# A change to a kernel

A Trainium2 kernel in raw Bass. Each change is traced through the code before it is run; then its result is given, and at the end why.

## The inputs

The reference program's inputs, by name, type and shape:

~~~text
x: float32 [32, 56, 128]
ctx_1024: float32 [32, 1500, 128]
L0_attn_Wq: float32 [128, 128]
L0_attn_Wk: float32 [128, 128]
L0_attn_Wv: float32 [128, 128]
L0_attn_Wa: float32 [128, 16]
L0_attn_Wg: float32 [128, 128]
L0_attn_Wo: float32 [128, 128]
L0_attn_A_log: float32 [16]
L0_attn_dt_bias: float32 [16]
L0_attn_rms_w: float32 [8]
L0_xattn_Wq: float32 [128, 128]
L0_xattn_bq: float32 [128]
L0_xattn_Wk: float32 [128, 128]
L0_xattn_bk: float32 [128]
L0_xattn_Wv: float32 [128, 128]
L0_xattn_bv: float32 [128]
L0_ffn_Wr: float32 [8, 128]
L0_ffn_Wg: float32 [8, 512, 128]
L0_ffn_Wu: float32 [8, 512, 128]
L0_ffn_Wd: float32 [8, 128, 512]
L1_attn_wq: float32 [128, 128]
L1_attn_wk: float32 [128, 128]
L1_attn_wv: float32 [128, 128]
L1_attn_wo: float32 [128, 128]
L1_xattn_Wq: float32 [128, 128]
L1_xattn_bq: float32 [128]
L1_xattn_Wk: float32 [128, 128]
L1_xattn_bk: float32 [128]
L1_xattn_Wv: float32 [128, 128]
L1_xattn_bv: float32 [128]
L1_xattn_Wo: float32 [128, 128]
L1_xattn_bo: float32 [128]
L1_ffn_router_w: float32 [128, 8]
L1_ffn_w1: float32 [8, 128, 512]
L1_ffn_b1: float32 [8, 512]
L1_ffn_w2: float32 [8, 512, 128]
L1_ffn_b2: float32 [8, 128]
L1_ffn_sw1: float32 [128, 512]
L1_ffn_sb1: float32 [512]
L1_ffn_sw2: float32 [512, 128]
L1_ffn_sb2: float32 [128]
~~~

## The kernel

This version passes the check below. Parts that the changes do not touch are left out, as marked.

~~~python
from contextlib import ExitStack
import numpy as np
import concourse.bass as bass
from concourse import mybir
F32 = mybir.dt.float32
F32R = mybir.dt.float32r
ALU = mybir.AluOpType
ACT = mybir.ActivationFunctionType
AX_X = mybir.AxisListType.X
B, L, D = 32, 56, 128
NT = B * L
S = 1500
# ... lines 13 to 17 left out
ST, SW = 12, S // 12
SB = 500
E, F = 8, 512
FT = F // 128
TT = NT // 128
CAPACITY = min(max(4, -(-2 * 5 * NT // (4 * E))), NT)
SLOTS = E * CAPACITY
XW = D + 2
EPS_LN = 1e-5
EPS32 = float(np.finfo(np.float32).eps)
# ... lines 28 to 30 left out
def constants():
    p = np.arange(128)
    out = {}
    out["ident"] = np.eye(128)
    out["mean"] = np.full((128, 128), 1.0 / D)
    out["centre"] = np.eye(128) - 1.0 / D
    out["head_sum"] = (p[:, None] // DH == p[None] // DH) * 1.0
    out["head_mean"] = out["head_sum"] / DH
    out["ones"] = np.ones((128, 128))
# ... lines 40 to 42 left out
    out["head_in_pair"] = ((p[:, None] > L + 4) & (p[:, None] < L + 5 + 2 * H) & ((p[:, None] - L - 5) % H == np.arange(H)[None])) * 1.0
    rows = ((p[None] % 64 == p[:, None]) & (p[:, None] < L)) * 1.0
    rows[L:L + 2, 0:L] = rows[L + 2:L + 4, 64:64 + L] = -1.0
    rows[L + 4, L:64] = rows[L + 4, 64 + L:128] = 1.0
    out["row_of"] = rows
    i = np.arange(L)
    real = (p % 64 < L)[:, None]
    out["hide"] = np.where(i[None] <= p[:, None] % 64, 0.0, HIDE)
    out["hide_later"] = np.where((p[:, None] <= i[None]) | (p[:, None] > L + 4), 0.0, HIDE)
    out["diag"] = (real & (p[:, None] % 64 == i[None])) * 1.0
    out["head_of"] = (p[:, None] // DH == np.arange(H)[None]) * 1.0
    out["head_in_group"] = (p[:, None] % 32 // DH == np.arange(HG)[None]) * 1.0
    pos = np.arange(L, dtype=np.float32)
    freqs = (1.0 / np.float32(10000.0) ** (np.arange(0, DH, 2, dtype=np.float32) / np.float32(DH))).astype(np.float32)
    ang = pos[:, None] * freqs[None]
    out["cos"] = np.tile(np.repeat(np.cos(ang), 2, axis=1).T, (H, 1))
    out["sin"] = np.tile(np.repeat(np.sin(ang), 2, axis=1).T, (H, 1))
    out["rank"] = np.tile(float(E) - np.arange(E), (128, 1))
    nine = p % 32
    out["head_of_three"] = ((nine[:, None] // 9 == np.arange(3)[None]) & (nine[:, None] < 27)) * 1.0
    of = np.where(nine < 27, nine // 9, 0)
# ... lines 64 to 71 stand in the diff
    for k, a in out.items():
        at[k] = (n, a.shape[1])
        parts.append(a.astype(np.float32))
        n += a.shape[1]
    return np.concatenate(parts, axis=1), at
def spread(ap, axis, n):
    ap = ap.unsqueeze(axis)
    shape = list(ap.shape)
    shape[axis] = n
    return ap.broadcast_to(shape)
# ... lines 82 to 84 left out
    def __init__(self, sem, per=1, credit=2):
        self.sem, self.per, self.credit = sem, per, credit
    def inc(self, instruction):
        instruction.then_inc(self.sem, 1)
    def wait(self, engine, slot, k=None):
# ... lines 90 to 94 left out
def rolled(engine, n, slot, lag=None, slot2=None):
# ... lines 96 to 135 left out
        g.nc.tensor.matmul(g.bank(bank)[:, 0:CW], g.c["ident"], g.consts[:, 0:CW], start=True, stop=True)
class Back:
    def __init__(self, g, tag, project, bias=None):
        self.g, self.project, self.bias = g, project, bias
        self.projected, self.added = (g.semaphore(f"{tag}_{n}") for n in ("back", "back_added"))
    def on_pe(self, c, bank):
        g, nc = self.g, self.g.nc
        for n, (weight, source) in enumerate(self.project):
# ... lines 144 to 154 left out
class Normal:
    def __init__(self, g, ctx, tag, project=(), bias=None, split=False, early=0):
# ... lines 157 to 162 left out
    def on_pe(self, pe, then=None):
# ... lines 164 to 171 left out
        def back(c):
# ... lines 173 to 204 left out
    def on_dve(self, dve):
# ... lines 206 to 215 left out
        for c in range(CH):
            dve.wait_ge(self.rooted, c + 1)
            v.tensor_tensor(chunk(g.xn, c), g.bank(c)[:, 0:CW], chunk(self.sd, c), ALU.mult).then_inc(self.normed, 1)
# ... lines 219 to 226 left out
def begin(g):
    nc = g.nc
    with ExitStack() as ctx:
        sem = lambda n: g.semaphore(f"n1_{n}")
# ... lines 231 to 290 left out
        def _(dve):
# ... lines 292 to 294 left out
            nc.vector.memset(g.ps[:, 0:7, :], 0.0).then_inc(filled, 1)
            dve.wait_ge(warmed, 1)
            nc.vector.memset(g.bank(7), 0.0).then_inc(filled, 1)
            for c in range(CH):
                dve.wait_ge(rooted, c + 1)
                nc.vector.tensor_tensor(chunk(g.xn, c), g.bank(c)[:, 0:CW], chunk(sd, c), ALU.mult).then_inc(normed, 1)
            dve.wait_ge(normed, CH)
def retention(g, ahead):
    nc, c_ = g.nc, g.c
    with ExitStack() as ctx:
        sem = lambda n: g.semaphore(f"ret_{n}")
        sb = lambda n, s, t=F32: ctx.enter_context(nc.sbuf_tensor(f"ret_{n}", s, t))
# ... lines 307 to 316 left out
        limited, logged, cleared = sem("limited"), sem("logged"), sem("cleared")
# ... lines 318 to 327 left out
        def load_rows(sp, p):
            for k in range(2):
                source = g.sums_dram[p, :, 64 * k:64 * k + L]
                sp.dma_start(hid[p % 3][L + 2 * k:L + 2 * k + 2].bitcast(F32), source.rearrange("(l h) i -> l h i", l=2)).then_inc(rows_in[p % 3], 16)
        with nc.Block() as block:
# ... lines 333 to 340 left out
            def _(pe):
# ... lines 342 to 366 left out
                nc.tensor.matmul(g.bank(2)[:, 0:PAIRS * H], c_["until"], decay[:].rearrange("p a h -> p (a h)"), start=True, stop=True).then_inc(sums_out, 1)
# ... lines 368 to 379 left out
                    mm = nc.tensor.transpose(g.bank(7)[:, n * 128:n * 128 + 128], parts[:, 4 * n:4 * n + 4].rearrange("p a l h -> p (a l h)").bitcast(F32), c_["ident"])
# ... lines 381 to 383 left out
            def _(pool):
                for u in range(2):
                    nc.gpsimd.memset(vm[u][:], 0.0).then_inc(cleared, 1)
                nc.gpsimd.tensor_copy(rows_to[:], spread(c_["row_of"], 1, PAIRS)).then_inc(cleared, 1)
                for w in range(3):
                    nc.gpsimd.tensor_tensor(hid[w][:], spread(c_["hide_later"], 1, H), spread(c_["head_in_pair"], 2, L), ALU.add).then_inc(cleared, 1)
                pool.wait_ge(cleared, 6)
            @block.scalar
            def _(act):
                def square(c):
                    act.wait_ge(projected, c + 1)
                    bank = 2 * (c % 3)
                    nc.scalar.activation(sq[:, :, c * CW:(c + 1) * CW], g.ps[:, bank:bank + 2, 0:CW], ACT.Square).then_inc(squared, 1)
# ... lines 397 to 428 left out
            def _(dve):
                dve.wait_ge(a_done, 1)
                z_in = g.bank(7)[:, 0:PAIRS * H].rearrange("p (a h) -> p a h", h=H)
                nc.vector.tensor_tensor(t0[:], z_in, spread(g.w["dt_bias"][:], 1, PAIRS), ALU.add).then_inc(v_step, 1)
# ... lines 433 to 435 left out
                nc.vector.tensor_tensor(t0[:], t0[:], spread(g.w["A_log"][:], 1, PAIRS), ALU.mult).then_inc(v_step, 1)
                def limit(c):
                    dve.wait_ge(summed, c + 1)
                    nc.vector.tensor_scalar(sq[:, :, c * CW:(c + 1) * CW], g.ps[:, 6:8, 0:CW], 1e-24, None, ALU.max).then_inc(limited, 1)
                limit(0)
                for c in range(CH):
# ... lines 442 to 444 left out
                    if c == CH - 1:
                        dve.wait_ge(sums_split, 1)
                        nc.vector.scalar_tensor_tensor(out=parts[:, :, 1, :], in0=g.bank(2)[:, 0:PAIRS * H].rearrange("p (a h) -> p a h", h=H), scalar=-1.0,
                                                       in1=parts[:, :, 0, :].bitcast(F32), op0=ALU.mult, op1=ALU.subtract).then_inc(sums_split, 1)
                    dve.wait_ge(rooted, c + 1)
                    nc.vector.tensor_tensor(chunk(qt, c), g.bank(bank)[:, 0:CW], chunk(sq[:, 0, :], c), ALU.mult)
                    nc.vector.tensor_tensor(chunk(kt, c), g.bank(bank + 1)[:, 0:CW], chunk(sq[:, 1, :], c), ALU.mult).then_inc(scaled, 1)
# ... lines 452 to 554 left out
        with nc.Block() as block:
# ... lines 556 to 560 left out
            def _(pe):
# ... lines 562 to 564 left out
                for c in range(CH):
                    pe.wait_ge(squared2, c + 1)
                    nc.tensor.matmul(g.bank(4 + c)[:, 0:CW], c_["head_mean"], chunk(sq1, c), start=True, stop=True).then_inc(meaned, 1)
# ... lines 568 to 583 left out
            def _(dve):
                dve.wait_ge(g.late_in, 16 * (len(g.small) - len(EARLY)))
                for name in ("q", "k"):
                    plain, turned = (g.w[f"Rw{name}{t}"][:].rearrange("p (a two) -> p a two", two=2) for t in "TS")
                    nc.vector.tensor_scalar(turned[:, :, 0], plain[:, :, 1], -1.0, None, ALU.mult).then_inc(turned_in, 1)
                    nc.vector.tensor_copy(turned[:, :, 1], plain[:, :, 0]).then_inc(turned_in, 1)
                dve.wait_ge(turned_in, 4)
                for c in range(CH):
                    dve.wait_ge(squared2, c + 1)
                    dve.wait_ge(gated, c + 1)
                    nc.vector.scalar_tensor_tensor(out=chunk(ot, c), in0=chunk(ot, c), scalar=g.w["rms_w"][:, 0:1], in1=chunk(gt, c),
                                                   op0=ALU.mult, op1=ALU.mult).then_inc(gmul, 1)
                for c in range(CH):
                    dve.wait_ge(rooted2, c + 1)
                    dve.wait_ge(gmul, c + 1)
                    nc.vector.tensor_tensor(chunk(g.xn, c), chunk(ot, c), chunk(sq2, c), ALU.mult).then_inc(normed2, 1)
                dve.wait_ge(normed2, CH)
class ContextAhead:
    def __init__(self, g, ctx):
        sb = lambda n, s: ctx.enter_context(g.nc.sbuf_tensor(f"ctx_{n}", s, F32))
# ... lines 604 to 608 left out
    def load(self, sp, p, w):
        for k in range(2):
            for a, b in ((0, 112), (112, SW)):
                source = self.g.d["ctx"][p * 2 + k].rearrange("(p t) d -> p t d", t=ST)
                sp.dma_start(self.cx[w][k][a:b], source[a:b]).then_inc(self.loaded[w], 16)
# ... lines 614 to 620 left out
def context_attention(g, ahead):
    nc, c_ = g.nc, g.c
    scale = 1.0 / float(np.float32(D) ** 0.5)
    with ExitStack() as ctx:
        sem = lambda n: g.semaphore(f"ctx_{n}")
        flow = lambda n, per=1: Flow(sem(n), per)
        sb = lambda n, s, t=F32: ctx.enter_context(nc.sbuf_tensor(f"ctx_{n}", s, t))
# ... lines 628 to 678 left out
                    z_turned.inc(nc.tensor.transpose(g.bank(7)[:, TURN], z[:], c_["ident"]))
# ... lines 680 to 819 left out
class Ahead:
    def __init__(self, g, ctx, tag, n, fetch):
        nc = g.nc
        sem = lambda name: g.semaphore(f"{tag}_{name}")
        sb = lambda name, s, t=F32: ctx.enter_context(nc.sbuf_tensor(f"{tag}_{name}", s, t))
# ... lines 825 to 831 left out
    def load(self, sp, e, u):
        self.w_low.wait(sp, e - 2)
        for k in range(self.n):
            to, source = self.fetch(self.raw[u], e, k)
            sp.dma_start(to, source).then_inc(self.loaded[u], 16)
# ... lines 837 to 844 left out
class Choice:
# ... lines 846 to 848 left out
        sb = lambda n, *s: ctx.enter_context(nc.sbuf_tensor(f"{tag}_{n}", [128, *s], F32))
# ... lines 850 to 852 left out
        self.row, self.total, self.by_expert = sb("row", 8, TT), sb("total", E), sb("by_expert", E, TT)
# ... lines 854 to 858 left out
    def on_pe_logits(self, bank, first=0, last=TT):
# ... lines 860 to 871 left out
    def on_pe_turn(self, pe, bank):
        pe.wait_ge(self.ready, 1)
        self.g.nc.tensor.transpose(bank[0:E * TT, 0:128], self.by_expert[:].rearrange("p e t -> p (e t)"), self.g.c["ident"]).then_inc(self.turned, 1)
    def on_act_copy(self, act, bank):
        act.wait_ge(self.turned, 1)
        self.g.nc.scalar.copy(self.ct[:], bank[0:E * TT, 0:128]).then_inc(self.copied, 1)
# ... lines 878 to 881 left out
    def step(self, dve, instruction):
        self.steps += 1
        instruction.then_inc(self.stepped, 1)
        dve.wait_ge(self.stepped, self.steps)
    def wide(self, r):
        return spread(self.row[:, r, :], 2, E)
    def keep_logits(self, dve, bank):
        v = self.g.nc.vector
        dve.wait_ge(self.logits_out, 1)
        v.tensor_copy(self.logits[:].rearrange("p t e -> p (t e)"), bank[:, 0:TT * E]).then_inc(self.logits_kept, 1)
        dve.wait_ge(self.logits_kept, 1)
        self.step(dve, v.tensor_reduce(self.row[:, 0, :], self.logits[:], AX_X, ALU.max))
        v.tensor_tensor(self.tmp[:], self.logits[:], self.wide(0), ALU.subtract).then_inc(self.centred, 1)
# ... lines 895 to 921 left out
    def picked_both(self, dve):
        self.g.nc.vector.tensor_copy(self.row[:, 6, :], self.row[:, 3, :]).then_inc(self.picked, 1)
# ... lines 924 to 931 left out
    def running_counts(self, dve, parts):
        v = self.g.nc.vector
        for k in parts:
            n, a, b = 1 << k, self.scan[k % 2], self.scan[1 - k % 2]
            v.tensor_copy(b[:, :, 0:n], a[:, :, 0:n]).then_inc(self.stepped, 1)
            v.tensor_tensor(b[:, :, n:TT], a[:, :, n:TT], a[:, :, 0:TT - n], ALU.add).then_inc(self.stepped, 1)
# ... lines 938 to 951 left out
    def weights(self, dve, op):
# ... lines 953 to 956 left out
        v.tensor_tensor(self.by_expert[:].rearrange("p e t -> p t e"), self.w1[:], self.wide(5), ALU.mult).then_inc(self.ready, 1)
def experts_relu(g, ahead):
    nc = g.nc
    UN = CH * FT
    LAG = 3
    with ExitStack() as ctx:
        sem = lambda n: g.semaphore(f"ffn_{n}")
        flow = lambda n, per=1: Flow(sem(n), per)
        sb = lambda n, s, t=F32: ctx.enter_context(nc.sbuf_tensor(f"ffn_{n}", s, t))
# ... lines 966 to 968 left out
        ow = [sb(f"ow{u}", [128, CW]) for u in range(2)]
        weights = [sem(f"weights{u}") for u in range(2)]
        norm, pick = Normal(g, ctx, "n3", [(g.w["XWv"][:], g.xn)], g.w["Xbv"][:, 0:1], split=True), Choice(g, ctx, "top0", g.w["FWrT"][:])
# ... lines 972 to 977 left out
        later = lambda e: not isinstance(e, int) or e > 0
        back = lambda e, j, n: (e, j + 1 - n) if j >= n else (e - 1, UN + j + 1 - n)
        with nc.Block() as block:
            @block.sync
            def _(sp):
                def slot(e, u, h):
# ... lines 984 to 988 left out
                    sp.dma_start(cb[u][:], spread(g.ct_dram[e], 0, 128)).then_inc(weights[u], 16)
# ... lines 990 to 993 left out
            def _(pool):
# ... lines 995 to 998 left out
                def remainder(e, j):
                    high.wait(pool, e, j + 1)
                    down_out.wait(pool, *back(e, j, 4))
# ... lines 1002 to 1005 left out
                def slot(e, u, h):
                    for j in range(UN):
                        if later(e):
                            made.wait(pool, e, j + 1)
                            down_out.wait(pool, *back(e, j, 4))
# ... lines 1011 to 1031 left out
            def _(pe):
# ... lines 1033 to 1038 left out
                def down(e, u, j):
# ... lines 1040 to 1043 left out
                    if f == 0:
                        weighted.wait(pe, e - 1, c + 1)
                        if c == CH - 1:
                            pe.wait_ge(pick.copied, 1)
# ... lines 1048 to 1051 left out
                def slot(e, u, h):
                    for j in range(UN):
# ... lines 1054 to 1057 left out
                        made.wait(pe, *back(e, j, 2))
                        if not later(e):
# ... lines 1060 to 1066 left out
                            if j == 7:
                                pe.wait_ge(pick.logits_kept, 1)
# ... lines 1069 to 1082 left out
            def _(act):
                give(act, rectified)
                norm.on_act(act)
                def round_up(e, j):
                    made.wait(act, e, j + 1)
                    down_out.wait(act, *back(e, j, 4))
                    high.inc(nc.scalar.copy(hh[:, j % 4, :], hf[:, j % 4, :]))
                def slot(e, u, h):
                    for j in range(UN):
# ... lines 1092 to 1097 left out
                        made.wait(act, *back(e, j, 2))
# ... lines 1099 to 1105 left out
            def _(dve):
# ... lines 1107 to 1109 left out
                def remainder(e, j):
                    high.wait(dve, e, j + 1)
                    down_out.wait(dve, *back(e, j, 4))
# ... lines 1113 to 1138 left out
                def slot(e, u, h):
                    for j in range(UN):
                        low.wait(dve, *back(e, j, 4))
                        rectified.wait(dve, e, j + 1)
                        made.inc(v.tensor_tensor(hf[:, j % 4, :], rg[:, j % 2, :], g.bank(5 + 2 * (j % 2))[:, 0:CW], ALU.mult))
# ... lines 1144 to 1162 left out
def experts0(g):
    with ExitStack() as ctx:
        def fetch(raw, e, k):
            source = g.d[("FWgT", "FWuT", "FWdT")[k]][e]
            if k < 2:
                return raw[:, k, :], source
            return raw[:, k, :].rearrange("p (f d) -> p f d", d=D), source.rearrange("(f p) d -> p f d", p=128)
        ahead = Ahead(g, ctx, "ffn", 3, fetch)
        experts_relu(g, ahead)
def causal_attention(g):
    nc, c_ = g.nc, g.c
    scale = DH ** -0.5
    with ExitStack() as ctx:
        sem = lambda n: g.semaphore(f"rot_{n}")
        flow = lambda n, per=1: Flow(sem(n), per, 4 if n in ("centred", "divided") else 2)
        sb = lambda n, s, t=F32: ctx.enter_context(nc.sbuf_tensor(f"rot_{n}", s, t))
        qt, va = sb("qt", [128, NT]), sb("va", [128, B, D])
        kt, ot = sb("kt", [128, NT]), g.xn
        turned = [sb(f"turned{u}", [128, 2, CW]) for u in range(2)]
        norm = Normal(g, ctx, "n4")
# ... lines 1183 to 1188 stand in the diff
        with nc.Block() as block:
            @block.tensor
            def _(pe):
# ... lines 1192 to 1208 left out
                                if b % 4 == 3:
                                    mm.then_inc(v_made, 1)
                pe.wait_ge(v_kept, 5)
# ... lines 1212 to 1225 stand in the diff
                    nc.gpsimd.memset(vm[u][:], 0.0).then_inc(laid, 1)
                for u in range(2):
                    nc.gpsimd.memset(pp[u][:], 0.0).then_inc(laid, 1)
# ... lines 1229 to 1244 left out
            def _(dve):
                norm.on_dve(dve)
                n = 0
                for c in range(CH):
                    for to in (qt[:], kt[:]):
# ... lines 1250 to 1252 left out
                        wide = lambda a: a.rearrange("p (b i) -> p b i", i=L)
                        by = lambda name: spread(c_[name], 1, CW // L)
                        nc.vector.tensor_tensor(wide(turned[n % 2][:, 0, :]), wide(g.bank(2 * (n % 2))[:, 0:CW]), by("cos"), ALU.mult)
                        nc.vector.tensor_tensor(wide(turned[n % 2][:, 1, :]), wide(g.bank(2 * (n % 2) + 1)[:, 0:CW]), by("sin"), ALU.mult).then_inc(half, 1)
# ... lines 1257 to 1385 left out
def head_attention(g):
    nc, c_ = g.nc, g.c
# ... lines 1388 to 1395 left out
    with ExitStack() as ctx:
        sem = lambda n: g.semaphore(f"hat_{n}")
        flow = lambda n, per=1: Flow(sem(n), per)
        sb = lambda n, s, t=F32: ctx.enter_context(nc.sbuf_tensor(f"hat_{n}", s, t))
# ... lines 1400 to 1409 left out
        om, on, rc = sb("om", [128, 3, L]), sb("on", [128, 2, L]), sb("rc", [128, 2 * L])
# ... lines 1411 to 1420 left out
        filled, biased, bias_out, cleared = (
            sem(n) for n in ("filled", "biased", "bias_out", "cleared"))
        obias = g.obias
# ... lines 1424 to 1430 left out
        with nc.Block() as block:
# ... lines 1432 to 1460 left out
            def _(pe):
# ... lines 1462 to 1522 left out
                def slot(p, u, h, keys, maxima, sums):
                    for i in range(IT):
# ... lines 1525 to 1531 left out
                        if sums and i == 0:
                            if isinstance(p, int) and p == 2:
                                pe.wait_ge(cleared, 3)
# ... lines 1535 to 1673 left out
            def _(dve):
                v = nc.vector
                dve.wait_ge(bias_out, 1)
                v.tensor_tensor(obias[:], g.bank(0)[:, 0:1], g.w["Hbo"][:], ALU.add).then_inc(biased, 1)
                norm.on_dve(dve)
                for u in range(2):
                    v.memset(vs[u][:, :, :, DH:V9], 1.0).then_inc(cleared, 1)
                dve.wait_ge(norm.logged, CH)
                v.memset(g.bank(PV), 1.0).then_inc(cleared, 1)
# ... lines 1683 to 1689 left out
                def pick(q):
# ... lines 1691 to 1704 left out
                def slot(p, u, h, keys, maxima, sums):
# ... lines 1706 to 1723 left out
                    if maxima:
# ... lines 1725 to 1730 left out
                        if isinstance(q, int) and q <= 1:
                            dve.wait_ge(cleared, 3)
                            dve.wait_ge(filled, 4)
                        shifted.inc(v.tensor_tensor(q3[1 - u][96:96 + ROWS].rearrange("p g c -> p (g c)").rearrange("p (r x) -> p r x", r=ROWS),
                                                    spread(g.bank(LAST)[96:96 + ROWS, 0:128], 1, ROWS),
                                                    spread(c_["own_chunk"][96:96 + ROWS, 0:ROWS], 2, 128), ALU.mult))
                staged(dve, B, slot)
                divide(B - 2)
                pick(B - 1)
# ... lines 1740 to 1765 left out
        slot(p, p % 2, p % 4, p < n, p - 1 < n, p - 2 < n, True)
class Route(Choice):
    def __init__(self, g, ctx, tag, router):
# ... lines 1769 to 1775 stand in the diff
        nc = self.g.nc
        pe.wait_ge((self.one, self.two)[k], 1)
        flat = self.hot[:, k].rearrange("p t e -> p (t e)")
        nc.tensor.matmul(bank[:, 224 * k:224 * k + 112], self.g.c["before"], flat, start=True, stop=True)
        nc.tensor.matmul(bank[:, 224 * k + 112:224 * k + 224], self.g.c["ones"], flat, start=True, stop=True).then_inc(self.tallied, 1)
    def take(self, dve, k):
        self.candidates(dve, k, (self.sc, self.rest)[k])
        v = self.g.nc.vector
        self.step(dve, v.tensor_reduce(self.row[:, 7, :], self.tmp[:], AX_X, ALU.max))
        v.tensor_tensor(self.hot[:, k], self.tmp[:], self.wide(7), ALU.is_equal).then_inc((self.one, self.two)[k], 1)
        dve.wait_ge((self.one, self.two)[k], 1)
    def place(self, dve, bank, k):
# ... lines 1788 to 1791 left out
        v.tensor_copy(a[:, 1:TT], by_tile(1)[:, 0:TT - 1]).then_inc(self.stepped, 1)
        self.steps += 2
        dve.wait_ge(self.stepped, self.steps)
        for n in (1, 2, 4, 8):
            v.tensor_copy(b[:, 0:n], a[:, 0:n]).then_inc(self.stepped, 1)
            v.tensor_tensor(b[:, n:TT], a[:, n:TT], a[:, 0:TT - n], ALU.add).then_inc(self.stepped, 1)
# ... lines 1798 to 1800 left out
        if k == 0:
            self.step(dve, v.tensor_tensor(self.total[:], a[:, TT - 1], by_tile(1)[:, TT - 1], ALU.add))
            self.step(dve, v.tensor_scalar(self.total[:], self.total[:], float(CAPACITY), None, ALU.min))
        self.step(dve, v.tensor_tensor(self.pos[:, k], by_tile(0), a, ALU.add))
        if k == 1:
            self.step(dve, v.tensor_tensor(self.pos[:, k], self.pos[:, k], spread(self.total[:], 1, TT), ALU.add))
        self.step(dve, v.scalar_tensor_tensor(out=self.hot[:, k], in0=self.pos[:, k], scalar=float(CAPACITY), in1=self.hot[:, k], op0=ALU.is_lt, op1=ALU.mult))
        self.step(dve, v.tensor_tensor(self.pos[:, k], self.pos[:, k], spread(self.g.c["slot_base"], 1, TT), ALU.add))
# ... lines 1809 to 1815 stand in the diff
            self.step(dve, v.tensor_reduce(self.row[:, 5 + k, :], self.w1[:], AX_X, ALU.add))
# ... lines 1817 to 1825 stand in the diff
    return nc.tensor.matmul(out, a_high, b_low, start=False, stop=stop, skip_group_check=True)
def experts1(g):
    nc, c_ = g.nc, g.c
    N, SETS, RAWS = E + 1, 6, 3
    UN = CH * FT
    RING, LAG, POOLED = 6, 4, 4
    HALF, PART = CAPACITY // 2, CAPACITY // 5
    LAST = FT * E
    GROUPS = [(0, 4), (4, 8), (8, 12), (12, 14)]
    with ExitStack() as ctx:
        sem = lambda n: g.semaphore(f"moe_{n}")
        sb = lambda n, s, t=F32: ctx.enter_context(nc.sbuf_tensor(f"moe_{n}", s, t))
        raw = [sb(f"raw{u}", [128, 2, F]) for u in range(RAWS)]
        wh, wl = ([sb(f"{n}{u}", [128, 2, F], F32R) for u in range(SETS)] for n in ("wh", "wl"))
        xh, xl = sb("xh", [128, NT], F32R), sb("xl", [128, NT], F32R)
        hf, hh, hl = sb("hf", [128, RING * CW]), sb("hh", [128, RING * CW], F32R), sb("hl", [128, RING * CW], F32R)
        b1, shared_b2 = sb("b1", [128, N, FT + 1]), sb("shared_b2", [128, 1])
        rows = [sb(f"rows{e}", [PART, 5, XW]) for e in range(E)]
# ... lines 1844 to 1852 stand in the diff
        w_high, w_low = ([sem(f"{n}{s}") for s in range(N)] for n in ("w_high", "w_low"))
        rounding, biases_in, biased = sem("rounding"), sem("biases_in"), sem("biased")
        x_high, x_low, rows_out, rows_kept, rows_doubled, named, sent_all = (
            sem(n) for n in ("x_high", "x_low", "rows_out", "rows_kept", "rows_doubled", "named", "sent_all"))
        up0, made0, high0, low0_pool, low0_dve, down0, mixed0 = (sem(n) for n in ("up0", "made0", "high0", "low0_pool", "low0_dve", "down0", "mixed0"))
        rows_in = [sem(f"rows_in{e}") for e in range(E)]
        turned, e_high, e_low, up, made, high_act, low, down, biased_out, turned_out, out_kept, lots_made = (
# ... lines 1860 to 1866 stand in the diff
        f128 = lambda f: slice(f * 128, f * 128 + 128)
        def low0_of(j):
            return (low0_pool, j + 1) if j < POOLED else (low0_dve, j + 1 - POOLED)
        with nc.Block() as block:
            @block.sync
            def _(sp):
                for s in range(N):
# ... lines 1874 to 1879 left out
                    if s == SETS - 1:
                        sp.wait_ge(sent_all, 16 * 2 * TT)
                        for e in range(E):
                            sp.dma_start(rows[e][:], g.slot_rows[e * CAPACITY:(e + 1) * CAPACITY].rearrange("(n p) c -> p n c", p=PART)).then_inc(rows_in[e], 16)
# ... lines 1884 to 1894 stand in the diff
                sp.wait_ge(stored, 16 * len(GROUPS))
            @block.gpsimd
            def _(pool):
# ... lines 1898 to 1904 left out
                for s in range(3):
                    split(s)
# ... lines 1907 to 1921 stand in the diff
                    for t in range(TT):
                        nc.gpsimd.indirect_dma_start(out=g.slot_rows, out_offset=bass.IndirectOffsetOnAxis(ap=pick.slot[:, k, t:t + 1], axis=0),
# ... lines 1924 to 1932 stand in the diff
            def _(pe):
                norm.on_pe(pe)
                pe.wait_ge(norm.normed, CH)
                pe.wait_ge(norm.logged, CH)
                pick.on_pe_logits(g.bank(3))
                for i, (a, b) in enumerate(GROUPS):
                    if i == 3:
                        pe.wait_ge(rows_kept, 1)
                    for t in range(a, b):
                        mm = nc.tensor.transpose(g.bank(i % 3)[:, (t - a) * D:(t - a + 1) * D], g.xn[:, t * 128:t * 128 + 128], c_["ident"])
# ... lines 1943 to 1945 left out
                def down_shared(j):
                    c, f = divmod(j, FT)
                    pe.wait_ge(*low0_of(j))
                    if f == 0 and c >= 2:
                        pe.wait_ge(pick.slotted, 2)
                    three(nc, g.bank(c)[:, 0:CW], wh[0][:, 1, f128(f)], wl[0][:, 1, f128(f)], ring0(hh, j), ring0(hl, j),
                          start=(f == 0), stop=(f == FT - 1)).then_inc(down0, 1)
                for j in range(UN):
# ... lines 1954 to 1959 left out
                    if j == 2:
                        pick.on_pe_tally(pe, g.bank(3), 0)
                    if j == 3:
                        pick.on_pe_tally(pe, g.bank(2), 1)
# ... lines 1964 to 1967 left out
                def turn(e):
# ... lines 1969 to 1971 left out
                    if e >= 3:
                        pe.wait_ge(out_kept, e - 2)
                    for n in range(5):
                        mm = nc.tensor.transpose(g.ps[:, 2:4, :].rearrange("p a b -> p (a b)")[:, n * PART if n < 4 else 512:(n * PART if n < 4 else 512) + PART],
                                                 rows[e][:, n, 0:D], c_["ident"][0:PART, 0:PART])
                    mm.then_inc(turned, 1)
                def turn_out(e):
# ... lines 1979 to 1982 left out
                    for n in range(5):
                        mm = nc.tensor.transpose(g.ps[0:PART, 2:4, :].rearrange("p a b -> p (a b)")[:, n * D:n * D + D], ot[e % 2][:, n * PART:(n + 1) * PART], c_["ident"])
# ... lines 1985 to 2025 left out
                    down_part(e, 1)
                down_part(E - 1, 2)
# ... lines 2028 to 2040 stand in the diff
                norm.on_act(act)
                for c in range(CH):
                    act.wait_ge(norm.normed, c + 1)
                    nc.scalar.copy(chunk(xh, c), chunk(g.xn, c)).then_inc(x_high, 1)
                pick.on_act_exp(act)
                nc.scalar.preload_act_table_set(SILU)
                act.wait_ge(norm.normed, CH)
                for i, (a, b) in enumerate(GROUPS):
                    act.wait_ge(rows_out, i + 1)
                    nc.scalar.copy(sent[:, 0, a:b, 0:D], g.bank(i % 3)[:, 0:(b - a) * D].rearrange("p (t d) -> p t d", d=D)).then_inc(rows_kept, 1)
# ... lines 2051 to 2073 left out
                def keep_high(e):
# ... lines 2075 to 2077 left out
                    nc.scalar.copy(eh[e % 2][:, 0:4 * PART], g.bank(2)[:, 0:4 * PART]).then_inc(e_high, 1)
                    nc.scalar.copy(eh[e % 2][:, 4 * PART:], g.bank(3)[:, 0:PART]).then_inc(e_high, 1)
# ... lines 2080 to 2085 left out
                for e in range(E):
                    for f in range(FT):
# ... lines 2088 to 2091 left out
                        nc.scalar.activation(ring(hf, n).rearrange("p (k x) -> p k x", k=2), g.ps[:, 4 + 2 * (n % 2):6 + 2 * (n % 2), 0:HALF],
# ... lines 2093 to 2101 left out
            def _(dve):
                v = nc.vector
                norm.on_dve(dve)
                pick.keep_logits(dve, g.bank(3))
                pick.probabilities(dve)
                pick.take(dve, 0)
                pick.without_best(dve, False)
                pick.take(dve, 1)
                pick.place(dve, g.bank(3), 0)
                pick.place(dve, g.bank(2), 1)
# ... lines 2112 to 2116 left out
                def mix(c):
                    dve.wait_ge(down0, FT * c + FT)
                    v.scalar_tensor_tensor(out=chunk(g.xt, c), in0=g.bank(c)[:, 0:CW], scalar=0.1, in1=chunk(g.xt, c), op0=ALU.mult, op1=ALU.add).then_inc(mixed0, 1)
# ... lines 2120 to 2122 left out
                        v.tensor_tensor(wl[s % SETS][:, k, :], raw[s % RAWS][:, k, :], wh[s % SETS][:, k, :].bitcast(F32), ALU.subtract).then_inc(w_low[s], 1)
                for j in range(POOLED, UN):
                    low_shared(j)
# ... lines 2126 to 2137 stand in the diff
                        dve.wait_ge(up, FT * (e - 1))
                    v.tensor_tensor(el[e % 2][:, 0:4 * PART], g.bank(2)[:, 0:4 * PART], eh[e % 2][:, 0:4 * PART].bitcast(F32), ALU.subtract).then_inc(e_low, 1)
                    v.tensor_tensor(el[e % 2][:, 4 * PART:], g.bank(3)[:, 0:PART], eh[e % 2][:, 4 * PART:].bitcast(F32), ALU.subtract).then_inc(e_low, 1)
# ... lines 2141 to 2145 left out
                def keep_sums(e):
                    dve.wait_ge(down, FT * e + FT)
                    if e >= 2:
                        dve.wait_ge(turned_out, e - 1)
                    v.tensor_scalar(ot[e % 2][:].rearrange("p (k x) -> p k x", k=2), g.ps[:, 0:2, 0:HALF], b1[:, e + 1, FT:FT + 1], None, ALU.add).then_inc(biased_out, 1)
                def keep_out(e):
# ... lines 2152 to 2158 stand in the diff
                        remainder(FT * e - 1)
                    remainder(FT * e)
                    if e:
# ... lines 2162 to 2164 left out
                    remainder(FT * e + 1)
                    remainder(FT * e + 2)
                    if e:
# ... lines 2168 to 2176 stand in the diff
                dve.wait_ge(biased, 1)
                for i, (a, b) in enumerate(GROUPS):
                    dve.wait_ge(joined, i + 1)
                    x = g.xt[:, a * 128:b * 128]
                    v.scalar_tensor_tensor(out=x, in0=g.bank(4 + i)[:, 0:(b - a) * 128], scalar=shared_b2[:, 0:1], in1=x, op0=ALU.add, op1=ALU.add).then_inc(added, 1)
def padded_heads(a):
    out = np.zeros((2, G, 32, a.shape[1]), a.dtype)
# ... lines 2184 to 2188 left out
SMALL = {
    "Wq": ("L0_attn_Wq", lambda a: a), "Wk": ("L0_attn_Wk", lambda a: a), "Wv": ("L0_attn_Wv", lambda a: a),
    "Wa": ("L0_attn_Wa", lambda a: a), "Wg": ("L0_attn_Wg", lambda a: a), "Wo": ("L0_attn_Wo", lambda a: a),
    "A_log": ("L0_attn_A_log", lambda a: np.tile(a, (128, 1))), "dt_bias": ("L0_attn_dt_bias", lambda a: np.tile(a, (128, 1))),
# ... lines 2193 to 2203 left out
    "rms_w": ("L0_attn_rms_w", lambda a: np.tile(a, H)[:, None]),
}
EARLY = ("Wq", "Wk", "Wa", "A_log", "dt_bias", "Wv")
def layouts(inputs):
    x = {"xT": inputs["x"].reshape(NT, D).T, "consts": constants()[0], "ctx": inputs["ctx_1024"],
         "FWgT": inputs["L0_ffn_Wg"].transpose(0, 2, 1), "FWuT": inputs["L0_ffn_Wu"].transpose(0, 2, 1),
         "FWdT": inputs["L0_ffn_Wd"].transpose(0, 2, 1), "ctxT": inputs["ctx_1024"].reshape(B, SW, ST, D).transpose(0, 3, 2, 1).reshape(B, D, S),
         "Mw1": np.concatenate([inputs["L1_ffn_sw1"][None], inputs["L1_ffn_w1"]]),
         "Mw2": np.concatenate([inputs["L1_ffn_sw2"][None], inputs["L1_ffn_w2"]]),
         "Mb1": np.concatenate([np.concatenate([inputs["L1_ffn_sb1"][None], inputs["L1_ffn_b1"]]).reshape(E + 1, FT, 128),
                                np.concatenate([inputs["L1_ffn_sb2"][None], inputs["L1_ffn_b2"]])[:, None, :]], axis=1).transpose(0, 2, 1)}
    for name, (source, lay) in SMALL.items():
        x[name] = lay(inputs[source])
    return {k: np.ascontiguousarray(v) for k, v in x.items()}
def decoder(nc, d, out, upto=99):
    g = Shared()
    g.nc, g.d, g.out, g.small = nc, d, out, list(SMALL)
    with ExitStack() as ctx:
        g.semaphores = []
        sb = lambda n, s, t=F32: ctx.enter_context(nc.sbuf_tensor(n, s, t))
        g.xt, g.xn, g.wide = sb("xt", [128, NT]), sb("xn", [128, NT]), sb("wide", [128, 2, TT * XW])
        g.spare = g.wide[:, :, 0:NT]
        _, at = constants()
        g.at = at
        g.consts = sb("constants", [128, sum(w for _, w in at.values())])
        g.c = {k: g.consts[:, a:a + w] for k, (a, w) in at.items()}
        g.w = {n: sb(f"w_{n}", list(d[n].shape)) for n in g.small}
# ... lines 2231 to 2239 stand in the diff
                  (experts0,), (causal_attention,),
                  (head_attention,), (experts1,)]
# ... lines 2242 to 2247 left out
def kernel(**inputs):
# ... lines 2249 to 2251 left out
    arrays = layouts({name: np.asarray(a) for name, a in inputs.items()})
    d = {name: nc.dram_tensor(name, a.shape, mybir.dt.from_np(a.dtype), kind="ExternalInput").ap() for name, a in arrays.items()}
    out = nc.dram_tensor("out", [D, NT], F32, kind="ExternalOutput").ap()
    decoder(nc, d, out)
    result = run_bass_kernel_spmd(nc, [arrays], core_ids=[0])
    return np.ascontiguousarray(result.results[0]["out"].T).reshape(B, L, D)
~~~

## The check

Each version is built for the chip and then run in the instruction-level simulator with its race detector on. The run must end, and the outputs must be finite and agree with the reference within bounds. A version can fail by a data race, a semaphore race, a deadlock, NaN or inf, wrong values, a read of memory that it has not written, or a refusal by the build. The simulator fills memory that was never written with NaN and refuses most reads of bytes that still belong to an earlier tile.

## Change 1, to the kernel above

~~~diff
--- before.py
+++ after.py
@@ -64,8 +64,7 @@
     out["spread_sum"] = ((p[:, None] // 32 == p[None] // 32) & (nine[:, None] == 9 * of[None] + 8)) * 1.0
     out["minus_ident"] = -np.eye(128)
     out["slot_base"] = np.tile(float(CAPACITY) * np.arange(E) - SLOTS, (128, 1))
-    token = np.arange(TT)[None] * 128 + p[:, None]
-    out["token_id"] = np.concatenate([token, NT + token], axis=1)
+    out["token_id"] = np.arange(TT + 5)[None] * 128.0 + p[:, None]
     out["own_chunk"] = (p[:, None] - 96 == np.arange(8)[None]) * 1.0
     at, parts = {}, []
     n = 0
@@ -1183,6 +1182,7 @@
         q_out, q_read, half, whole, v_made, v_kept = sem("q_out"), sem("q_read"), sem("half"), sem("whole"), sem("v_made"), sem("v_kept")
         sums_begun, laid = sem("sums_begun"), sem("laid")
         emptied, cleared = sem("emptied"), sem("cleared")
+        empty = sb("empty", [128, 5, XW])
         unit, hidden4 = sb("unit", [128, 128], F32R), sb("hidden4", [128, HG * L], F32R)
         vm = [sb(f"vm{u}", [128, 4 * (D + 2 * DH)]) for u in range(2)]
         pp = [sb(f"pp{u}", [128, H, 64]) for u in range(2)]
@@ -1212,14 +1212,16 @@
                 keep_warm(g, 4, 2)
             @block.sync
             def _(sp):
-                sp.wait_ge(emptied, 2)
-                sp.dma_start(g.slot_rows.rearrange("(n p) c -> p n c", p=128), spread(g.empty[:], 1, SLOTS // 128)).then_inc(cleared, 16)
-                sp.dma_start(g.token_rows.rearrange("(n p) c -> p n c", p=128), spread(g.empty[:, 0:D], 1, 2 * TT)).then_inc(cleared, 16)
-                sp.wait_ge(cleared, 32)
+                sp.wait_ge(emptied, 3)
+                for n in range(5):
+                    sp.dma_start(g.slot_rows.rearrange("(m n p) c -> n p m c", p=128, n=5)[n], spread(empty[:, n], 1, SLOTS // 640)).then_inc(cleared, 16)
+                sp.dma_start(g.token_rows.rearrange("(n p) c -> p n c", p=128), spread(empty[:, 0, 0:D], 1, TT + 5)).then_inc(cleared, 16)
+                sp.wait_ge(cleared, 16 * 6)
             @block.gpsimd
             def _(pool):
-                nc.gpsimd.memset(g.empty[:, 0:D], 0.0).then_inc(emptied, 1)
-                nc.gpsimd.memset(g.empty[:, D:XW], 1.0).then_inc(emptied, 1)
+                nc.gpsimd.memset(empty[:, :, 0:D], 0.0).then_inc(emptied, 1)
+                nc.gpsimd.memset(empty[:, :, D + 1:XW], 0.0).then_inc(emptied, 1)
+                nc.gpsimd.tensor_copy(empty[:, :, D].bitcast(mybir.dt.int32), c_["token_id"][:, TT:TT + 5]).then_inc(emptied, 1)
                 nc.gpsimd.tensor_copy(unit[:], c_["ident"]).then_inc(laid, 1)
                 nc.gpsimd.tensor_copy(hidden4[:].rearrange("p (h i) -> p h i", h=HG), spread(c_["hide"], 1, HG)).then_inc(laid, 1)
                 for u in range(2):
@@ -1769,7 +1771,7 @@
         super().__init__(g, ctx, tag, router)
         nc = g.nc
         self.slot = ctx.enter_context(nc.sbuf_tensor(f"{tag}_slot", [128, 2, TT], mybir.dt.int32))
-        self.share = ctx.enter_context(nc.sbuf_tensor(f"{tag}_share", [128, 2, TT], F32))
+        self.inverse = ctx.enter_context(nc.sbuf_tensor(f"{tag}_inverse", [128, TT], F32))
         self.one, self.two = (g.semaphore(f"{tag}_{n}") for n in ("one", "two"))
         self.tallied, self.slotted, self.shared = (g.semaphore(f"{tag}_{n}") for n in ("tallied", "slotted", "shared"))
     def on_pe_tally(self, pe, bank, k):
@@ -1809,7 +1811,7 @@
         self.step(dve, v.tensor_tensor(self.tmp[:], self.pos[:, k], self.hot[:, k], ALU.mult))
         self.step(dve, v.tensor_reduce(self.row[:, 4, :], self.tmp[:], AX_X, ALU.add))
         v.tensor_scalar(self.slot[:, k], self.row[:, 4, :], float(SLOTS), None, ALU.add).then_inc(self.slotted, 1)
-    def shares(self, dve):
+    def inverses(self, dve):
         v = self.g.nc.vector
         for k in range(2):
             self.step(dve, v.tensor_tensor(self.w1[:], self.sc[:], self.hot[:, k], ALU.mult))
@@ -1817,9 +1819,7 @@
         dve.wait_ge(self.slotted, 2)
         self.step(dve, v.tensor_tensor(self.row[:, 4, :], self.row[:, 5, :], self.row[:, 6, :], ALU.add))
         self.step(dve, v.tensor_scalar(self.row[:, 4, :], self.row[:, 4, :], EPS32, None, ALU.max))
-        self.step(dve, v.reciprocal(self.row[:, 7, :], self.row[:, 4, :]))
-        for k in range(2):
-            v.tensor_tensor(self.share[:, k], self.row[:, 5 + k, :], self.row[:, 7, :], ALU.mult).then_inc(self.shared, 1)
+        v.reciprocal(self.inverse[:], self.row[:, 4, :]).then_inc(self.shared, 1)
 def three(nc, out, a_high, a_low, b_high, b_low, start=True, stop=True):
     nc.tensor.matmul(out, a_high, b_high, start=start, stop=False, skip_group_check=True)
     nc.tensor.matmul(out, a_low, b_high, start=False, stop=False, skip_group_check=True)
@@ -1844,9 +1844,9 @@
         eh, el = ([sb(f"{n}{u}", [128, CAPACITY], F32R) for u in range(2)] for n in ("eh", "el"))
         ot = [sb(f"ot{u}", [128, CAPACITY]) for u in range(2)]
         ow = [sb(f"ow{u}", [PART, 5, D]) for u in range(2)]
-        back = [sb(f"back{u}", [128, 2, 4, D]) for u in range(2)]
+        back = [sb(f"back{i}", [128, 4, D]) for i in range(4)]
         sent = g.wide[:].rearrange("p k (t c) -> p k t c", c=XW)
-        lots = g.wide[:].rearrange("p k x -> p (k x)")[:, 0:2 * TT * D].rearrange("p (k t i) -> p k t i", k=2, t=TT)
+        lots = g.wide[:].rearrange("p k x -> p (k x)")[:, 0:TT * D].rearrange("p (t i) -> p t i", t=TT)
         norm = Normal(g, ctx, "n6", [(g.w[f"HWo{n}"][:], g.spare[:, n, :]) for n in range(2)], g.obias[:, 0:1], early=3)
         pick = Route(g, ctx, "top1", g.w["Rrouter"][:])
         raw_in = [sem(f"raw_in{u}") for u in range(RAWS)]
@@ -1860,7 +1860,7 @@
             sem(n) for n in ("turned", "e_high", "e_low", "up", "made", "high_act", "low", "down", "biased_out",
                              "turned_out", "out_kept", "lots_made"))
         out_sent = [sem(f"out_sent{e}") for e in range(E)]
-        back_in = [sem(f"back_in{u}") for u in range(2)]
+        back_in = [sem(f"back_in{i}") for i in range(4)]
         joined, added, stored = sem("joined"), sem("added"), sem("stored")
         ring0 = lambda t, j: t[:, (j % RING) * CW:(j % RING + 1) * CW]
         ring = lambda t, j: t[:, (j % FT) * CAPACITY:(j % FT + 1) * CAPACITY]
@@ -1884,11 +1884,8 @@
                 for e in range(E):
                     sp.wait_ge(out_sent[e], 16 * 5)
                 for i, (a, b) in enumerate(GROUPS):
-                    if i >= 2:
-                        sp.wait_ge(joined, i - 1)
-                    for k in range(2):
-                        source = g.token_rows[k * NT + a * 128:k * NT + b * 128].rearrange("(t p) d -> p t d", p=128)
-                        sp.dma_start(back[i % 2][:, k, 0:b - a, :], source).then_inc(back_in[i % 2], 16)
+                    source = g.token_rows[a * 128:b * 128].rearrange("(t p) d -> p t d", p=128)
+                    sp.dma_start(back[i][:, 0:b - a, :], source).then_inc(back_in[i], 16)
                 for i, (a, b) in enumerate(GROUPS):
                     sp.wait_ge(added, i + 1)
                     sp.dma_start(g.out[:, a * 128:b * 128], g.xt[:, a * 128:b * 128]).then_inc(stored, 16)
@@ -1907,15 +1904,17 @@
                 for c in range(CH):
                     pool.wait_ge(x_high, c + 1)
                     nc.gpsimd.tensor_tensor(chunk(xl, c), chunk(g.xn, c), chunk(xh, c).bitcast(F32), ALU.subtract).then_inc(x_low, 1)
-                nc.gpsimd.tensor_copy(sent[:, :, :, D].bitcast(mybir.dt.int32), c_["token_id"].rearrange("p (k t) -> p k t", k=2)).then_inc(named, 1)
-                nc.gpsimd.memset(sent[:, :, :, D + 1], 0.0).then_inc(named, 1)
+                nc.gpsimd.tensor_copy(sent[:, :, :, D].bitcast(mybir.dt.int32), spread(c_["token_id"][:, 0:TT], 1, 2)).then_inc(named, 1)
                 for i, (a, b) in enumerate(GROUPS):
                     pool.wait_ge(rows_kept, i + 1)
                     nc.gpsimd.tensor_copy(sent[:, 1, a:b, 0:D], sent[:, 0, a:b, 0:D]).then_inc(rows_doubled, 1)
                 for j in range(POOLED):
                     pool.wait_ge(high0, j + 1)
                     nc.gpsimd.tensor_tensor(ring0(hl, j), ring0(hf, j), ring0(hh, j).bitcast(F32), ALU.subtract).then_inc(low0_pool, 1)
-                pool.wait_ge(named, 2)
+                for k in range(2):
+                    pool.wait_ge((pick.one, pick.two)[k], 1)
+                    nc.gpsimd.tensor_copy(sent[:, k, :, D + 1], pick.row[:, 2 + k, :]).then_inc(named, 1)
+                pool.wait_ge(named, 3)
                 pool.wait_ge(rows_doubled, len(GROUPS))
                 for k in range(2):
                     pool.wait_ge(pick.slotted, k + 1)
@@ -1924,9 +1923,11 @@
                                                      in_=sent[:, k, t, :], in_offset=None, bounds_check=SLOTS - 1, oob_is_err=False).then_inc(sent_all, 16)
                 def send(e):
                     pool.wait_ge(out_kept, e + 1)
+                    if e:
+                        pool.wait_ge(out_sent[e - 1], 16 * 5)
                     for n in range(5):
                         nc.gpsimd.indirect_dma_start(out=g.token_rows, out_offset=bass.IndirectOffsetOnAxis(ap=rows[e][:, n, D:D + 1].bitcast(mybir.dt.int32), axis=0),
-                                                     in_=ow[e % 2][:, n, :], in_offset=None, bounds_check=2 * NT - 1, oob_is_err=False).then_inc(out_sent[e], 16)
+                                                     in_=ow[e % 2][:, n, :], in_offset=None, bounds_check=NT + 639, compute_op=ALU.add).then_inc(out_sent[e], 16)
                 for e in range(E):
                     send(e)
             @block.tensor
@@ -2028,13 +2029,11 @@
                 down_part(E - 1, 3)
                 pe.wait_ge(out_kept, E - 1)
                 turn_out(E - 1)
-                pe.wait_ge(lots_made, 2)
+                pe.wait_ge(lots_made, 1)
                 for i, (a, b) in enumerate(GROUPS):
-                    pe.wait_ge(back_in[i % 2], 32 * (i // 2 + 1))
+                    pe.wait_ge(back_in[i], 16)
                     for t in range(a, b):
-                        for k in range(2):
-                            mm = nc.tensor.matmul(g.bank(4 + i)[:, (t - a) * 128:(t - a + 1) * 128], back[i % 2][:, k, t - a, :], lots[:, k, t, :],
-                                                  start=(k == 0), stop=(k == 1))
+                        mm = nc.tensor.matmul(g.bank(4 + i)[:, (t - a) * 128:(t - a + 1) * 128], back[i][:, t - a, :], lots[:, t, :], start=True, stop=True)
                     mm.then_inc(joined, 1)
             @block.scalar
             def _(act):
@@ -2126,12 +2125,12 @@
                     if j in (4, 8, 12):
                         rest(2 + j // 4)
                     if j == 6:
-                        pick.shares(dve)
+                        pick.inverses(dve)
                     if j % FT == 1 and j >= 9:
                         mix((j - 9) // FT)
                 mix(2)
                 mix(3)
-                dve.wait_ge(pick.shared, 2)
+                dve.wait_ge(pick.shared, 1)
                 def keep_low(e):
                     dve.wait_ge(e_high, 2 * e + 2)
                     if e >= 2:
@@ -2152,7 +2151,8 @@
                     dve.wait_ge(turned_out, e + 1)
                     if e >= 2:
                         dve.wait_ge(out_sent[e - 2], 16 * 5)
-                    v.tensor_copy(ow[e % 2][:].rearrange("p n d -> p (n d)"), g.ps[0:PART, 2:4, :].rearrange("p a b -> p (a b)")[:, 0:5 * D]).then_inc(out_kept, 1)
+                    v.tensor_tensor(ow[e % 2][:], g.ps[0:PART, 2:4, :].rearrange("p a b -> p (a b)")[:, 0:5 * D].rearrange("p (n d) -> p n d", d=D),
+                                    rows[e][:, :, D + 1:D + 2].broadcast_to([PART, 5, D]), ALU.mult).then_inc(out_kept, 1)
                 keep_low(0)
                 for e in range(E):
                     if e:
@@ -2168,9 +2168,9 @@
                         keep_out(e - 1)
                     if 2 <= e <= 4:
                         rest(SETS + e - 2)
-                    if e in (1, 2):
+                    if e == 1:
                         dve.wait_ge(sent_all, 16 * 2 * TT)
-                        v.tensor_tensor(lots[:, e - 1], spread(c_["ident"], 1, TT), spread(pick.share[:, e - 1], 2, 128), ALU.mult).then_inc(lots_made, 1)
+                        v.tensor_tensor(lots[:], spread(c_["ident"], 1, TT), spread(pick.inverse[:], 2, 128), ALU.mult).then_inc(lots_made, 1)
                 remainder(LAST - 1)
                 keep_sums(E - 1)
                 keep_out(E - 1)
@@ -2231,9 +2231,9 @@
         g.eps_ln, g.eps_rms, g.eps_alpha = sb("eps_ln", [128, 1]), sb("eps_rms", [128, 1]), sb("eps_alpha", [128, 1])
         g.ps = ctx.enter_context(nc.psum_tensor("banks", [128, 8, 512], F32))
         g.bank = lambda k: g.ps[:, k, :]
-        g.obias, g.empty = sb("obias", [128, 1]), sb("empty", [128, XW])
+        g.obias = sb("obias", [128, 1])
         g.slot_rows = nc.dram_tensor("slot_rows", [SLOTS, XW], F32).ap()
-        g.token_rows = nc.dram_tensor("token_rows", [2 * NT, D], F32).ap()
+        g.token_rows = nc.dram_tensor("token_rows", [NT + 640, D], F32).ap()
         g.ct_dram = nc.dram_tensor("expert_weights", [E, NT], F32).ap()
         g.sums_dram = nc.dram_tensor("decay_sums", [PAIRS, 2 * H, 128], F32).ap()
         stages = [(begin,), (retention_and_context,),
~~~

### Trace

1. The diff, hunk by hunk:
 - `token_id` shrinks from 28 to TT+5 = 19 columns.
 - `causal_attention` gets a local `empty` [128, 5, XW]; `slot_rows` is filled by five DMAs and `token_rows` by one; `emptied` is waited at 3 and `cleared` at 96.
 - `Route.share` becomes `inverse` [128, TT]; `shared` goes from two increments to one.
 - `back` becomes four tiles with four semaphores, and `lots` loses its k axis.
 - `sp` loads each group once and drops the `joined` wait.
 - Pool writes column D+1 of `sent` from `pick.row` and waits `named` at 3; `send` accumulates and waits for the previous expert.
 - PE does one matmul per t; DVE multiplies by `rows[e][:, :, D+1]` in `keep_out`; `lots` is built once.
 - `g.empty` goes; `token_rows` has NT+640 rows.

2. Constants. NT = 1792, TT = 14, CAPACITY = ceil(17920/32) = 560, SLOTS = 4480, PART = 112, XW = 130. Columns 0..13 of `token_id` give 0..1791. Columns 14..18 give 1792 + 128n + p, so 1792..2431, and 2431 = NT + 639.

3. Filling `empty`. Pool writes 0:128, then D+1:130 (one column), then column D as int32 from `c_["token_id"][:, TT:TT + 5]`, which is [128, 5] on both sides. Every byte is written, each write adds one to `emptied`, and `sp.wait_ge(emptied, 3)` covers all three.

4. Clearing DRAM. `(m n p) c -> n p m c` with p = 128, n = 5 gives m = 7; indexing [n] leaves [128, 7, 130], and `spread(empty[:, n], 1, SLOTS // 640)` is [128, 7, 130]. Row 640m + 128n + p gets id 1792 + (row mod 640), so all 4480 rows are written. `token_rows` has 2432 = 19·128 rows, and the spread has 19. Six DMAs of 16 make 96, and only the full total is waited for, so shared increments cannot mislead. `sp` keeps the block open until the reads of `empty` have ended.

5. Does any accumulating DMA meet a repeated row? The Trainium skill's DMA page states that a destination index repeated in one accumulate DMA keeps one addend, and that an accumulate loses against another access of the same bytes in flight. Within expert e the slots are 560 consecutive rows. Unfilled ones have ids by row mod 640, and 560 < 640, so they are distinct. Filled ones hold tokens; the two choices of a token go to different experts, because `without_best` removes the first before `take(dve, 1)`. So the five DMAs of an expert touch distinct rows.

6. Across experts a token or padding id may recur. `pool.wait_ge(out_sent[e - 1], 16 * 5)` stands before the DMAs of e: for e = 1 it needs 80 on `out_sent[0]`, for e = 7 80 on `out_sent[6]`. Each semaphore gets exactly 5·16. The read-modify-writes of different experts are therefore serial. Issue from GpSimd is what that page requires for accumulate.

7. Could that wait deadlock? Pool's remaining work is only `send`; the DMAs of e-1 were issued and need no engine. DVE's `keep_out(e)` waits `out_sent[e - 2]`, already issued by Pool after `out_kept` e-1. No cycle.

8. Out of bounds in `send`: `oob_is_err=False` is gone. Ids run 0..2431 and the bound is NT+639 = 2431, so no index exceeds it. Previously the empty rows relied on 1.0's bits being out of range; those bits no longer occur.

9. Column D+1 of `sent`. Does Pool read `pick.row[:, 2 + k, :]` after it is written? `take` calls `candidates` before the increment of `one`/`two`; `candidates` is left out, so that it keeps the maximum in row 2+k is not visible. The printed code names rows 0, 3, 4, 5, 6, 7, and later printed writers (`place`, `inverses`) use 4, 5, 6, and `take` 7; none rewrites 2 or 3. `picked_both` copying row 3 fits a second-best score there.

10. Pool's new waits: `one` and `two` come from DVE before its tally waits. Pool reaches them after `low0_pool` for j < 4, so PE's shared work is already fed, and the old code waited `slotted`, which comes later still. No cycle. `named` gets 1 + 2 = 3, and `pool.wait_ge(named, 3)` precedes the indirect DMAs. Earlier writes of column D lie after the `x_high` waits, where `g.spare` is finished.

11. `keep_out`. Output [112, 5, 128]; in0 is 640 contiguous PSUM columns split 5×128; in1 is [112, 5, 1] broadcast to 128. One PSUM input, one SBUF input, legal on VectorE. Who orders `rows[e]` before this read? DVE has no direct `rows_in` wait. PE's `turn(e)` reads `rows[e]` and must follow the load; its wait line is among those left out, but the passing read needs one. PE then issues `turn_out(e)`, and `dve.wait_ge(turned_out, e + 1)` follows it. `rows[e]` is never refilled. Empty slots have weight 0.0 and finite expert output, so they add 0.

12. Arithmetic. `hot` after `place` is masked by capacity, so rows 5 and 6 hold kept scores, and `inverse` = 1/max(sum, EPS32). A dropped choice has slot SLOTS, is skipped by the bound, and adds nothing. Kept rows arrive times their score; the product with `inverse` equals the old share. Both dropped: 0 times about 8.4e6 is 0.

13. `lots` is wide[0:1792], inside the k = 0 half of 1820. `dve.wait_ge(sent_all, 16 * 2 * TT)` = 448 covers all 28 reads. `inverse` is read after `dve.wait_ge(pick.shared, 1)`, matched by the single reciprocal increment. Shapes are [128, 14, 128] throughout. PE waits `lots_made` 1, incremented once at e = 1.

14. The joins. `sp` waits all `out_sent[e]` at 80 before the loads. `back[i]` has its own buffer, so losing the `joined` wait frees nothing early. `back_in[i]` gets one 16. The matmul is [128 tokens, D] against [128, 128], start and stop in one; group 3 has t = 12, 13 and two loaded tiles.

15. Space. `back` stays 8192 bytes; `inverse` is 56 against 112; global `empty` loses 520; `causal_attention` gains 2600, net 2080. The total cannot be formed from the printed lines. Two more semaphores are added.

16. Weighing: no printed line gives a fault. The riskiest new access is the accumulate into shared token rows, closed by `pool.wait_ge(out_sent[e - 1], 16 * 5)` plus the mod-640 ids. Residual doubt lies in the contents of rows 2 and 3, in space in the attention stage, and in the accumulate form of the builder. The forecast is that it passes.

Verdict before the run: it passes the check (chance of passing: 82 in 100).

### Result

The version passed the check. It also gave the right result on a Trainium2 chip.

## Why change 1 passed

A near version failed with a data race:

~~~text
RaceCondition: Single-core race (core 0)
READ(token_rows) without proper synchronization with prior op WRITE(token_rows) that updates moe_out_sent2 to 64, but this READ only waited on moe_out_sent2 >= 0. Both are SDMA packets (numbered per (queue, engine) ring, over the whole run, in the order their producers registered them): prior is packet #41 on SWDGE queue 0 (qPoolDynamic) engine 10; current is packet #42 on SWDGE queue 0 (qPoolDynamic) engine 12: different SDMA engines of one queue, and nothing but a waited semaphore orders packets across engines. Remedy: wait the earlier DMA's semaphore before issuing the later one, or keep ev [cut]
[cut]
~~~

From that version to this one:

~~~diff
--- before.py
+++ after.py
@@ -65,5 +65,5 @@
     out["minus_ident"] = -np.eye(128)
     out["slot_base"] = np.tile(float(CAPACITY) * np.arange(E) - SLOTS, (128, 1))
-    out["token_id"] = np.arange(TT + 1)[None] * 128.0 + p[:, None]
+    out["token_id"] = np.arange(TT + 5)[None] * 128.0 + p[:, None]
     out["own_chunk"] = (p[:, None] - 96 == np.arange(8)[None]) * 1.0
     at, parts = {}, []
@@ -1183,4 +1183,5 @@
         sums_begun, laid = sem("sums_begun"), sem("laid")
         emptied, cleared = sem("emptied"), sem("cleared")
+        empty = sb("empty", [128, 5, XW])
         unit, hidden4 = sb("unit", [128, 128], F32R), sb("hidden4", [128, HG * L], F32R)
         vm = [sb(f"vm{u}", [128, 4 * (D + 2 * DH)]) for u in range(2)]
@@ -1213,12 +1214,13 @@
             def _(sp):
                 sp.wait_ge(emptied, 3)
-                sp.dma_start(g.slot_rows.rearrange("(n p) c -> p n c", p=128), spread(g.empty[:], 1, SLOTS // 128)).then_inc(cleared, 16)
-                sp.dma_start(g.token_rows.rearrange("(n p) c -> p n c", p=128), spread(g.empty[:, 0:D], 1, TT + 1)).then_inc(cleared, 16)
-                sp.wait_ge(cleared, 32)
+                for n in range(5):
+                    sp.dma_start(g.slot_rows.rearrange("(m n p) c -> n p m c", p=128, n=5)[n], spread(empty[:, n], 1, SLOTS // 640)).then_inc(cleared, 16)
+                sp.dma_start(g.token_rows.rearrange("(n p) c -> p n c", p=128), spread(empty[:, 0, 0:D], 1, TT + 5)).then_inc(cleared, 16)
+                sp.wait_ge(cleared, 16 * 6)
             @block.gpsimd
             def _(pool):
-                nc.gpsimd.memset(g.empty[:, 0:D], 0.0).then_inc(emptied, 1)
-                nc.gpsimd.memset(g.empty[:, D + 1:XW], 0.0).then_inc(emptied, 1)
-                nc.gpsimd.tensor_copy(g.empty[:, D:D + 1].bitcast(mybir.dt.int32), c_["token_id"][:, TT:TT + 1]).then_inc(emptied, 1)
+                nc.gpsimd.memset(empty[:, :, 0:D], 0.0).then_inc(emptied, 1)
+                nc.gpsimd.memset(empty[:, :, D + 1:XW], 0.0).then_inc(emptied, 1)
+                nc.gpsimd.tensor_copy(empty[:, :, D].bitcast(mybir.dt.int32), c_["token_id"][:, TT:TT + 5]).then_inc(emptied, 1)
                 nc.gpsimd.tensor_copy(unit[:], c_["ident"]).then_inc(laid, 1)
                 nc.gpsimd.tensor_copy(hidden4[:].rearrange("p (h i) -> p h i", h=HG), spread(c_["hide"], 1, HG)).then_inc(laid, 1)
@@ -1926,5 +1928,5 @@
                     for n in range(5):
                         nc.gpsimd.indirect_dma_start(out=g.token_rows, out_offset=bass.IndirectOffsetOnAxis(ap=rows[e][:, n, D:D + 1].bitcast(mybir.dt.int32), axis=0),
-                                                     in_=ow[e % 2][:, n, :], in_offset=None, bounds_check=NT + 127, compute_op=ALU.add).then_inc(out_sent[e], 16)
+                                                     in_=ow[e % 2][:, n, :], in_offset=None, bounds_check=NT + 639, compute_op=ALU.add).then_inc(out_sent[e], 16)
                 for e in range(E):
                     send(e)
@@ -2230,7 +2232,7 @@
         g.ps = ctx.enter_context(nc.psum_tensor("banks", [128, 8, 512], F32))
         g.bank = lambda k: g.ps[:, k, :]
-        g.obias, g.empty = sb("obias", [128, 1]), sb("empty", [128, XW])
+        g.obias = sb("obias", [128, 1])
         g.slot_rows = nc.dram_tensor("slot_rows", [SLOTS, XW], F32).ap()
-        g.token_rows = nc.dram_tensor("token_rows", [NT + 128, D], F32).ap()
+        g.token_rows = nc.dram_tensor("token_rows", [NT + 640, D], F32).ap()
         g.ct_dram = nc.dram_tensor("expert_weights", [E, NT], F32).ap()
         g.sums_dram = nc.dram_tensor("decay_sums", [PAIRS, 2 * H, 128], F32).ap()
~~~

The likeliest break was the accumulating scatter in `send(e)`: its five DMAs have no wait between them, so their destination rows must be disjoint. Trainium's DMA skill page gives the rule: nothing holds the bytes between an accumulate's read and its write, so between two accumulates on the same bytes, wait for the earlier DMA's semaphore.

Disjointness comes from the fill of `slot_rows`. `spread(empty[:, n], 1, SLOTS // 640)` gives slot row r the id 1792 + r mod 640. An expert holds 560 consecutive slots, so its empty slots carry different ids. Its filled slots name different tokens below 1792. Between experts, `pool.wait_ge(out_sent[e - 1], 16 * 5)` orders the DMAs.

The near version wrote one column of 128 padding ids, so ids repeated modulo 128. Each DMA covers 112 slots, and two neighbouring DMAs full of empty slots share 96 ids. The message fits: the prior write brings `moe_out_sent2` to 64, which is the fourth 16 of expert 2, and the read had waited only for 0. The reader is likely the fifth DMA, since expert 3 waits for 80. Those padding rows receive 0.0 and are never loaded back, so harm to the output on a chip looks unlikely (not run).

The trace in hindsight. The forecast was right. Step 5 decided it, with step 6: 560 consecutive slots under a period of 640 give distinct ids, and experts are serialised at 80. It named the very hazard on which the near version failed.

One number is too high. Step 15 says "net 2080"; it leaves out the nine dropped `token_id` columns, 36 bytes, so the attention stage grows by 2600 − 520 − 36 = 2044. The closing does not depend on it.

Step 9 rested on the left-out `candidates`, and step 11 on a left-out wait for `rows_in`. The pass settles the doubts about rows 2 and 3, the space, and the builder's accumulate form.

To carry over. When scatters into shared rows become accumulating DMAs, check that the indices, padding ids included, are distinct over all DMAs issued without a wait between them. Compare the period of the padding ids with the whole unordered batch (here 640 against 560), since a period of 128 covers only one DMA of 112.
